# A change to a kernel

A Trainium2 kernel in raw Bass. Each change is traced through the code before it is run; then its result is given, and at the end why.

## The inputs

The reference program's inputs, by name, type and shape:

~~~text
x: float32 [4, 512, 512]
ctx_512: float32 [4, 512, 128]
L0_xattn_W0: float32 [8, 128, 64]
L0_xattn_a_self0: float32 [8, 64]
L0_xattn_a_neigh0: float32 [8, 64]
L0_xattn_b0: float32 [8, 64]
L0_xattn_W1: float32 [8, 512, 64]
L0_xattn_a_self1: float32 [8, 64]
L0_xattn_a_neigh1: float32 [8, 64]
L0_xattn_b1: float32 [8, 64]
L0_ffn_gate_w: float32 [64, 512]
L0_ffn_gate_up_proj: float32 [64, 512, 384]
L0_ffn_down_proj: float32 [64, 192, 512]
L0_ffn_shared_gate_w: float32 [384, 512]
L0_ffn_shared_up_w: float32 [384, 512]
L0_ffn_shared_down_w: float32 [512, 384]
~~~

## The kernel

This version passes the check below. Parts that the changes do not touch are left out, as marked.

~~~python
from contextlib import ExitStack
import concourse.bass as bass
import concourse.mybir as mybir
F32 = mybir.dt.float32
U32 = mybir.dt.uint32
I32 = mybir.dt.int32
F16 = mybir.dt.float16
ALU = mybir.AluOpType
ACT = mybir.ActivationFunctionType
AX_X = mybir.AxisListType.X
P = 128
B, N, D = 4, 512, 512
FIN, H, O = 128, 8, 64
T = B * N
NT = T // P
TB = N // P
KC = D // P
E, TOPK, CAP = 64, 6, 128
I = 192
# ... lines 20 to 44 left out
def allocate(nc, ctx, k):
    def sb(name, shape, dt=F32):
        return ctx.enter_context(nc.sbuf_tensor(name, shape, dt))
    k.x = sb("x", [P, NT, D])
# ... lines 49 to 54 left out
    k.mhalf = sb("mhalf", [P, NT])
    k.mv = sb("mv", [P, NT, 2])
    k.rstd = sb("rstd", [P, NT])
# ... lines 58 to 65 left out
    k.token = sb("token", [P, NT])
    k.psum = [ctx.enter_context(nc.psum_tensor(f"bank{i}", [P, 512], F32)) for i in range(8)]
def main_block(nc, k, a):
    with ExitStack() as ctx:
        def sb(name, shape, dt=F32):
            return ctx.enter_context(nc.sbuf_tensor(name, shape, dt))
        def sem(name):
            return ctx.enter_context(nc.semaphore(name))
        with ExitStack() as early:
            def er(name, shape, dt=F32):
                return early.enter_context(nc.sbuf_tensor(name, shape, dt))
# ... lines 77 to 82 left out
        top = sb("top", [P, NT, 8])
        top_ix = sb("top_ix", [P, NT, 8], U32)
        node = sb("node", [P, NT], U32)
        node2 = sb("node2", [P, NT], U32)
        sumsq = sb("sumsq", [P, NT])
        gap = sb("gap", [P, NT])
# ... lines 89 to 97 left out
        token_i = sb("token_i", [P, NT], I32)
# ... lines 99 to 107 left out
        with ExitStack() as first:
            def at(name, shape, dt=F32):
                return first.enter_context(nc.sbuf_tensor(name, shape, dt))
# ... lines 111 to 120 left out
            with ExitStack() as early:
                nodes = early.enter_context(nc.sbuf_tensor("nodes", [P, NT, FIN], F32))
# ... lines 123 to 137 left out
            sel = at("sel", [P, NT, E], F16)
            seen = at("seen", [P, B, E], F16)
# ... lines 140 to 145 left out
            rest = at("rest", [P, E], F16)
            resttok = at("resttok", [P, E], F16)
            rhi = at("rhi", [P, E], F16)
            rlo = at("rlo", [P, E], F16)
            rows = at("rows", [P, 2, TB, D])
        gu_w = sb("gu_w", [P, U, KC, 2 * I])
        dn_w = sb("dn_w", [IH, U, 2, D])
        shid1 = sb("shid1", [P, SC, N])
        gxT = sb("gxT", [P, 2, KC, P])
        eg = sb("eg", [P, I])
        hid = sb("hid", [P, 2, IH])
        hidT = sb("hidT", [IH, 2, 2, P])
        gx = sb("gx", [P, GX, ROW])
        y = sb("y", [P, YB, D])
        shid = [shid0, shid1]
        nodes_in = [sem(f"nodes_in{b}") for b in range(B)]
        x_in = [sem(f"x_in{b}") for b in range(B)]
        w0_in, b0_in, small_in, w1_in, b1_in, raw_in = (sem(s) for s in ("w0_in", "b0_in", "small_in", "w1_in", "b1_in", "raw_in"))
        consts, vch, pch = sem("consts"), sem("vch"), sem("pch")
        node_ready, top_ready, ix_ready = (sem(s) for s in ("node_ready", "top_ready", "ix_ready"))
        node2_in = [sem(f"node2_in{j}") for j in range(2)]
        node_stored = [sem(f"node_stored{j}") for j in range(2)]
        feat_out = [sem(f"feat_out{t}") for t in range(TB)]
        picked_in = [sem(f"picked_in{t}") for t in range(TB)]
        turn_done, turn_sb = sem("turn_done"), sem("turn_sb")
        l1_done, l1_exp, h1_ready = (sem(s) for s in ("l1_done", "l1_exp", "h1_ready"))
        l2_done, s2_ready, l2_exp, z2_ready, x2_ready = (sem(s) for s in ("l2_done", "s2_ready", "l2_exp", "z2_ready", "x2_ready"))
        absw_done, colsum_done, colsum_read = (sem(s) for s in ("absw_done", "colsum_done", "colsum_read"))
        abs_small, abs_nodes, squared, sq_ready, sq_rstd = (
            sem(s) for s in ("abs_small", "abs_nodes", "squared", "sq_ready", "sq_rstd"))
        stats_ready, stats_done = sem("stats_ready"), sem("stats_done")
        var_ready, rstd_ready, xn_ready = (sem(s) for s in ("var_ready", "rstd_ready", "xn_ready"))
        rows_out = [sem(f"rows_out{j}") for j in range(2)]
        wts_out = [sem(f"wts_out{j}") for j in range(2)]
        logits, below_ready, exp_done, rsum_ready, wts_full = (
            sem(s) for s in ("logits", "below_ready", "exp_done", "rsum_ready", "wts_full"))
        sel_ready, seen_ready, pos_done, lo_ready, onehot_ready, tbl_done = (
            sem(s) for s in ("sel_ready", "seen_ready", "pos_done", "lo_ready", "onehot_ready", "tbl_done"))
        resthot_ready, resttbl_done, cross2_ready, spare_done = (
            sem(s) for s in ("resthot_ready", "resttbl_done", "cross2_ready", "spare_done"))
        cross_ready, fin_done, table_ready = (sem(s) for s in ("cross_ready", "fin_done", "table_ready"))
        sup_done, sg_ready, shid_ready, sdn_done, x3_ready, x3_out, x2_out, sd_ready = (
            sem(s) for s in ("sup_done", "sg_ready", "shid_ready", "sdn_done", "x3_ready", "x3_out", "x2_out", "sd_ready"))
        w_in = [sem(f"ew_in{u}") for u in range(U)]
        g_in = [sem(f"eg_in{u}") for u in range(GX)]
        gT_done, gxT_ready, gu_done, eg_ready, hid_ready, hT_done, hidT_ready, dn_done, y_ready, shared_added = (
            sem(s) for s in ("egT_done", "gxT_ready", "gu_done", "eg_ready", "hid_ready",
                             "hT_done", "hidT_ready", "dn_done", "y_ready", "shared_added"))
        half_added = [sem(f"half_added{h}") for h in range(2)]
        halves_ready = sem("halves_ready")
        bank = k.psum
        L1, L2, XT = bank[1:3], bank[3:5], bank[5:7]
        LG, RPOS, RFIN, LIST = slice(0, 256), slice(256, 320), slice(320, 384), slice(384, 448)
        POS, TBL, RTB, ST = bank[0], bank[7], bank[3], bank[4]
        CS = (bank[0], bank[7])
        UP = bank[1:3]
        GT, GU, HT, DN = bank[5:7], (bank[0], bank[7]), bank[3], bank[4]
        wt = []
        for c in range(KC):
            wt.append(([gate_raw[:, :].rearrange("e (p c) -> e c p", c=KC)[:, c, :]], E, k.gateT[:, c, :]))
        for c in range(KC):
            for g in range(2):
                wt.append(([raw[:, g * SC + s, :].rearrange("q (p c) -> q c p", c=KC)[:, c, :] for s in range(SC)],
                           P, k.upT[:, c, g * SI:(g + 1) * SI]))
# ... lines 210 to 226 stand in the diff
        units = 10
        spread = E - 12
        def first_unit(e):
            return min(e * units * (B - 1) // spread, units * (B - 1))
        def whole_batches(e):
            return first_unit(e) // units
# ... lines 233 to 239 stand in the diff
            def _(sp):
                def load_nodes(b):
                    sp.dma_start(nodes[:, b * TB:(b + 1) * TB, :],
                                 a["ctx"][b * N:(b + 1) * N, :].rearrange("(p t) f -> p t f", t=TB)).then_inc(nodes_in[b], 16)
                def load_x(b):
                    sp.dma_start(k.x[:, b * TB:(b + 1) * TB, :],
                                 a["x"][b].rearrange("(p t) d -> p t d", t=TB)).then_inc(x_in[b], 16)
                def store_node(b):
                    sp.wait_ge(node_ready, b + 1)
                    sp.dma_start(a[f"node_dram{b}"].rearrange("(p t) u -> p (t u)", t=TB),
                                 node[:, b * TB:(b + 1) * TB]).then_inc(node_stored[b % 2], 16)
                def store_feat(n):
                    b, t = n // TB, n % TB
                    sp.wait_ge(z2_ready, n + 1)
                    sp.dma_start(a[f"feat_dram{b}"].rearrange("(p t) d -> p t d", t=TB)[:, t, :], feat[:, t, :]).then_inc(feat_out[t], 16)
                def store_x2(b):
                    sp.wait_ge(x2_ready, (b + 1) * TB)
                    sp.dma_start(a["out"][b * N:(b + 1) * N, :].rearrange("(p t) d -> p t d", t=TB),
                                 k.x[:, b * TB:(b + 1) * TB, :]).then_inc(x2_out, 16)
                def load_expert(e):
                    u = e % U
                    for h in range(2):
                        sp.dma_start(gu_w[:, u, 2 * h:2 * h + 2, :],
                                     a["gate_up"][e].rearrange("(p c) n -> p c n", c=KC)[:, 2 * h:2 * h + 2, :]).then_inc(w_in[u], 16)
                    for j in range(2):
                        sp.dma_start(dn_w[:, u, j, :], a["down"][e].rearrange("(p j) n -> p j n", j=2)[:, j, :]).then_inc(w_in[u], 16)
                load_nodes(0)
                sp.dma_start(w0[:].rearrange("f (h o) -> f h o", h=H),
                             a["W0"].rearrange("h f o -> f h o")).then_inc(w0_in, 16)
                sp.dma_start(w1[:].rearrange("p h c o -> p h (c o)"),
# ... lines 270 to 287 stand in the diff
                        store_node(node_after[n])
                store_x2(1)
                store_x2(2)
                sp.wait_ge(l2_exp, NT)
                sp.wait_ge(z2_ready, NT)
                sp.wait_ge(x2_ready, NT)
                sp.wait_ge(abs_nodes, 2)
                load_expert(0)
                store_x2(3)
                for e in range(1, U):
                    load_expert(e)
                sp.wait_ge(x3_ready, TB)
                sp.dma_start(a["out"][0:N, :].rearrange("(p t) d -> p t d", t=TB), k.x[:, 0:TB, :]).then_inc(x3_out, 16)
                for e in range(U, E):
                    sp.wait_ge(dn_done, e - U + 1)
                    load_expert(e)
            @block.gpsimd
            def _(pool):
# ... lines 306 to 316 left out
                nc.gpsimd.iota(token_i[:], pattern=[[N, B], [1, TB]], base=1, channel_multiplier=TB)
# ... lines 318 to 325 left out
                nc.gpsimd.tensor_copy(k.token[:], token_i[:])
                nc.gpsimd.affine_select(out=k.tri[:], in_=k.tri[:], compare_op=ALU.is_gt, fill=0.0,
                                        base=0, pattern=[[1, P]], channel_multiplier=-1)
                nc.gpsimd.affine_select(out=k.strict[:], in_=k.strict[:], compare_op=ALU.is_gt, fill=0.0,
                                        base=0, pattern=[[1, P]], channel_multiplier=-1)
                nc.gpsimd.affine_select(out=k.upto[:], in_=k.upto[:], compare_op=ALU.is_ge, fill=0.0,
                                        base=0, pattern=[[1, P]], channel_multiplier=-1)
                nc.gpsimd.memset(k.pick_a[:, mid], 1.0)
                count(nc.gpsimd.memset(k.pick_z[:, mid], 1.0))
                nc.gpsimd.affine_select(out=k.tri[:], in_=k.tri[:], compare_op=ALU.not_equal, fill=1.0 / (2 * SLO) - 0.5,
                                        base=0, pattern=[[1, P]], channel_multiplier=-1)
                nc.gpsimd.affine_select(out=k.pick_a[:, mid], in_=k.pick_a[:, mid], compare_op=ALU.is_ge, fill=0.0,
                                        base=0, pattern=[[-8, SHI]], channel_multiplier=1)
                count(nc.gpsimd.affine_select(out=k.pick_z[:, mid], in_=k.pick_z[:, mid], compare_op=ALU.is_ge, fill=0.0,
                                              base=-8 * (SHI - 1), pattern=[[8, SHI]], channel_multiplier=1))
                nc.gpsimd.affine_select(out=k.pick_a[:, mid], in_=k.pick_a[:, mid], compare_op=ALU.is_ge, fill=0.0,
                                        base=7, pattern=[[8, SHI]], channel_multiplier=-1)
                count(nc.gpsimd.affine_select(out=k.pick_z[:, mid], in_=k.pick_z[:, mid], compare_op=ALU.is_ge, fill=0.0,
                                              base=8 * (SHI - 1) + 7, pattern=[[-8, SHI]], channel_multiplier=-1))
                pool.sem_inc(consts, 1)
                def node_of_node(b):
                    pool.wait_ge(node_stored[b % 2], 16 * (b // 2 + 1))
                    for t in range(b * TB, (b + 1) * TB):
                        pool.indirect_dma_start(
                            node2[:, t:t + 1], None, a[f"node_dram{b}"],
                            bass.IndirectOffsetOnAxis(ap=node[:, t:t + 1], axis=0)).then_inc(node2_in[b % 2], 16)
                def pick(b):
                    pool.wait_ge(node2_in[b % 2], 16 * TB * (b // 2 + 1))
                    for t in range(TB):
                        pool.wait_ge(feat_out[t], 16 * (b + 1))
                    if b:
                        pool.wait_ge(x2_ready, b * TB)
                    for t in range(TB):
                        pool.indirect_dma_start(
                            picked[:, t, :], None, a[f"feat_dram{b}"],
                            bass.IndirectOffsetOnAxis(ap=node2[:, b * TB + t:b * TB + t + 1], axis=0)).then_inc(picked_in[t], 16)
                def add(b):
                    for t in range(TB):
                        n = b * TB + t
                        pool.wait_ge(picked_in[t], 16 * (b + 1))
                        pool.wait_ge(squared, n + 1)
                        nc.gpsimd.tensor_tensor(k.x[:, n, :], k.x[:, n, :], picked[:, t, :], ALU.add).then_inc(x2_ready, 1)
                def scale(b):
# ... lines 369 to 445 left out
                pool.wait_ge(x2_out, 16 * (B - 1))
# ... lines 447 to 462 left out
                pool.wait_ge(shared_added, 16 * (B - 1))
            @block.tensor
            def _(pe):
# ... lines 466 to 469 left out
                def nodes_turn(b):
                    pe.wait_ge(nodes_in[b], 16)
                    to = begin_turn(("nodes", b))
                    for t in range(TB):
                        last = nc.tensor.transpose(to[:, t * P:(t + 1) * P], nodes[:, b * TB + t, :], k.ident[:])
                    last.then_inc(turn_done, 1)
                def weight_turn(j):
                    parts, r, dst = wt[j]
                    if j == 0:
                        pe.wait_ge(raw_in, 64)
                    to = begin_turn(("wt", j))
# ... lines 481 to 483 left out
                def xn_turn(n):
                    pe.wait_ge(xn_ready, n + 1)
                    to = begin_turn(("xn", n))
                    for c in range(KC):
                        last = nc.tensor.transpose(to[:, c * P:(c + 1) * P], rows[:, (n // TB) % 2, n % TB, c * P:(c + 1) * P],
                                                   k.ident[:])
                    last.then_inc(turn_done, 1)
                def first_layer(b, c):
                    m = b * KC + c
                    if c == 0:
                        pe.wait_ge(turn_sb, turn[("nodes", b)] + 1)
                    if m >= 2:
                        pe.wait_ge(l1_exp, m - 1)
                    nc.tensor.matmul(L1[c % 2][:], w0[:].rearrange("f (p c) -> f c p", c=KC)[:, c, :], ctxT[:, b % 2, :],
                                     start=True, stop=True).then_inc(l1_done, 1)
                def second_layer(b, t):
                    n = b * TB + t
                    if n >= 2:
                        pe.wait_ge(s2_ready, n - 1)
                    if n == 0:
                        pe.wait_ge(w1_in, 16)
                    for c in range(KC):
                        if t == 0:
                            pe.wait_ge(h1_ready, b * KC + c + 1)
                        last = nc.tensor.matmul(L2[t % 2][:], h1T[:, b % 2, c, t * P:(t + 1) * P], w1[:, :, c, :],
                                                start=(c == 0), stop=(c == KC - 1))
                    last.then_inc(l2_done, 1)
                def gate(b):
                    pe.wait_ge(turn_sb, turn[("xn", b * TB + TB - 1)] + 1)
                    to = begin_turn(("lg", b))
# ... lines 514 to 517 left out
                def turn_logits(b):
                    pe.wait_ge(turn_sb, turn[("lg", b)] + 1)
# ... lines 520 to 526 left out
                def place(b):
                    pe.wait_ge(sel_ready, b + 1)
                    if b:
                        pe.wait_ge(seen_ready, b)
                    else:
                        nc.tensor.matmul(POS[:, RPOS], k.tri[:], rest[:], start=True, stop=True)
                    mine = sel[:, b * TB:(b + 1) * TB, :]
                    last = nc.tensor.matmul(POS[:, LG], k.tri[:], mine.rearrange("p t e -> p (t e)"), start=True, stop=False)
                    if b:
                        last = nc.tensor.matmul(POS[:, LG], k.eighth[:],
                                                seen[:, b:b + 1, :].broadcast_to([P, TB, E]), start=False, stop=False)
                    for t in range(TB - 1):
                        nc.tensor.matmul(POS[:, (t + 1) * E:TB * E], k.upto[:],
                                         mine[:, t:t + 1, :].broadcast_to([P, TB - 1 - t, E]), start=False, stop=False)
                    for t in range(1, TB):
                        last = nc.tensor.matmul(POS[:, 0:t * E], k.strict[:],
                                                mine[:, t:t + 1, :].broadcast_to([P, t, E]), start=False, stop=(t == TB - 1))
                    last.then_inc(pos_done, 1)
                def invert(b):
# ... lines 546 to 548 left out
                    for t in range(TB):
                        for g in range(EG):
                            last = nc.tensor.matmul(TBL[:, g * 64:(g + 1) * 64], ones_hi[:, t, g].rearrange("p a e -> p (a e)"),
                                                    ones_lo[:, t, :, g * 8:(g + 1) * 8],
                                                    start=(b == 0 and t == 0 and g == 0), stop=(b == B - 1 and t == TB - 1),
                                                    skip_group_check=True)
                    last.then_inc(tbl_done, 1)
                def invert_rest():
                    pe.wait_ge(resthot_ready, 1)
                    pe.wait_ge(s2_ready, NT)
# ... lines 559 to 567 left out
                def half_up(b, s, g):
# ... lines 569 to 576 left out
                    else:
                        pe.wait_ge(l1_exp, NT)
# ... lines 579 to 595 left out
                def unit(u):
                    b, r = u // units, u % units
                    if r < 2 * SC:
                        half_up(b, r // 2, r % 2)
                    else:
                        shared_down(b, r - 2 * SC)
# ... lines 602 to 604 left out
                for c in range(KC):
                    first_layer(0, c)
                nodes_turn(1)
                for n in range(NT):
                    b, t = n // TB, n % TB
                    if b + 1 < B:
                        first_layer(b + 1, t)
                    if t == TB - 1 and b + 2 < B:
                        nodes_turn(b + 2)
                    second_layer(b, t)
                    for j in wt_of(n):
                        weight_turn(j)
                    if n == 2 * TB - 1:
                        pe.wait_ge(absw_done, KC + 1)
                        pe.wait_ge(consts, 2)
                        nc.tensor.matmul(CS[0][0:1, :], k.eighth[:, 0:1], absw0[:], start=True, stop=True)
                        for c in range(KC):
                            last = nc.tensor.matmul(CS[1][0:1, :], k.eighth[:, 0:1], absw1[:, :, c, :], start=(c == 0), stop=(c == KC - 1))
# ... lines 623 to 637 stand in the diff
                    xn_turn(2 * TB + t)
                gate(2)
                turn_logits(2)
                unit(1)
                invert(1)
                invert_rest()
                pe.wait_ge(cross2_ready, 1)
                pe.wait_ge(sel_ready, 3)
                collect(RFIN, cross2, k.pick_z, lambda lo_: lo_).then_inc(spare_done, 1)
                place(2)
                for t in range(TB):
                    xn_turn(3 * TB + t)
                gate(3)
                turn_logits(3)
                unit(2)
                invert(2)
                place(3)
                unit(3)
# ... lines 656 to 665 left out
                for u in range(4, units):
                    unit(u)
# ... lines 668 to 684 left out
                for e in range(E):
# ... lines 686 to 695 left out
                    for u in range(first_unit(e), first_unit(e + 1)):
                        unit(units + u)
# ... lines 698 to 706 left out
            def _(act):
# ... lines 708 to 710 left out
                def copy_nodes(b):
                    if b >= 2:
                        act.wait_ge(l1_done, (b - 1) * KC)
                    evict(("nodes", b), ctxT[:, b % 2, :], lambda src: src[:])
                def copy_weight(j):
                    parts, r, dst = wt[j]
                    evict(("wt", j), dst, lambda src: src[:, 0:r * len(parts)])
                def copy_xn(n):
                    if n == 0:
                        act.wait_ge(colsum_done, 1)
                    evict(("xn", n), xnT[:, :, n * P:(n + 1) * P], lambda src: src[:].rearrange("p (c q) -> p c q", c=KC))
                def copy_logits(b):
                    if b:
                        act.wait_ge(logits, b)
                    evict(("lg", b), lgT[:], lambda src: src[0:E, :])
                def first_layer(b, c):
                    m = b * KC + c
                    act.wait_ge(l1_done, m + 1)
                    if m >= 2:
                        act.wait_ge(h1_ready, m - 1)
                    if b >= 2 and c == 0:
                        act.wait_ge(l2_done, (b - 1) * TB)
                    nc.scalar.activation(ex1[:, c % 2, :], L1[c % 2][:], ACT.Exp, bias=b0t[:, c:c + 1])
                    nc.scalar.activation(h1T[:, b % 2, c, :], L1[c % 2][:], ACT.Relu,
                                         bias=b0t[:, c:c + 1]).then_inc(l1_exp, 1)
                def second_layer(b, t):
                    n = b * TB + t
                    act.wait_ge(s2_ready, n + 1)
                    if n >= 2:
                        act.wait_ge(z2_ready, n - 1)
                    nc.scalar.activation(ex2[:, t % 2, :], s2[:, t % 2, :], ACT.Exp)
                    if b:
                        act.wait_ge(feat_out[t], 16 * b)
                    nc.scalar.activation(feat[:, t, :], s2[:, t % 2, :], ACT.Relu).then_inc(l2_exp, 1)
                def squares(n):
                    act.wait_ge(x_in[n // TB], 16)
                    if n >= 2:
                        act.wait_ge(squared, n - 1)
                    nc.scalar.activation(square[:, n % 2, :], k.x[:, n, :], ACT.Square, accum_out=sumsq[:, n:n + 1]).then_inc(squared, 1)
                def norm(n):
                    b, t = n // TB, n % TB
                    if t == 0:
                        act.wait_ge(rstd_ready, b + 1)
                        if b >= 2:
                            act.wait_ge(rows_out[b % 2], 16)
                    nc.scalar.activation(rows[:, b % 2, t, :].rearrange("q (c p) -> q p c", c=KC),
                                         k.x[:, n, :].rearrange("q (p c) -> q p c", c=KC), ACT.Identity,
                                         scale=k.rstd[:, n:n + 1], bias=shift[:, b % 2, t:t + 1]).then_inc(xn_ready, 1)
# ... lines 759 to 768 left out
                    last.then_inc(exp_done, 1)
                def silu(b, s):
                    m = b * SC + s
                    act.wait_ge(sup_done, 2 * m + 1)
                    if m >= 2:
                        act.wait_ge(shid_ready, m - 1)
                    nc.scalar.activation(sg[:, m % 2, :], UP[0][:], ACT.Silu).then_inc(sg_ready, 1)
                def keep_shared(b, t):
                    n = b * TB + t
                    act.wait_ge(sdn_done, n + 1)
                    if t == 0:
                        act.wait_ge(x2_out, 16 * (B - 1))
                    nc.scalar.activation(k.x[:, n, :], UP[t % 2][:], ACT.Copy).then_inc(sd_ready, 1)
                act.dma_start(b0t[:], a["b0"].rearrange("h o -> (h o)").rearrange("(p c) -> p c", c=KC)).then_inc(b0_in, 16)
                act.dma_start(b1bc[:], a["b1"].rearrange("h o -> (h o)").rearrange("(u d) -> u d", u=1)
                              .broadcast_to([P, H * O])).then_inc(b1_in, 16)
                copy_nodes(0)
                act.wait_ge(b0_in, 16)
# ... lines 787 to 833 stand in the diff
                gate_exp(1)
                act.wait_ge(squared, NT)
                silu(0, 0)
# ... lines 837 to 843 stand in the diff
                for j in range(4):
                    nc.scalar.activation(small[:, j, :], small[:, j, :], ACT.Abs,
                                         accum_out=bounds[:, 3 + j:4 + j]).then_inc(abs_small, 1)
                nc.scalar.activation(small[:, 4, :], small[:, 4, :], ACT.Abs).then_inc(abs_small, 1)
                gate_exp(3)
                silu(0, 2)
                def unit(u):
                    b, r = u // units, u % units
                    if r < 2 * SC:
                        if r % 2 == 0:
                            silu(b, r // 2)
                    else:
                        keep_shared(b, r - 2 * SC)
                def gx_copy(e):
                    act.wait_ge(gT_done, e + 1)
                    if e >= 2:
                        act.wait_ge(gu_done, e - 1)
                    nc.scalar.activation(gxT[:, e % 2, :, :].rearrange("p c q -> p (c q)"), GT[e % 2][:],
                                         ACT.Copy).then_inc(gxT_ready, 1)
                gx_copy(0)
                for e in range(E):
# ... lines 865 to 870 left out
                    for u in range(first_unit(e), first_unit(e + 1)):
                        unit(units + u)
            @block.vector
            def _(dve):
# ... lines 875 to 879 left out
                def first_layer(b, c):
                    m = b * KC + c
                    dve.wait_ge(l1_exp, m + 1)
                    nc.vector.scalar_tensor_tensor(h1T[:, b % 2, c, :], ex1[:, c % 2, :], -1.0,
                                                   h1T[:, b % 2, c, :], ALU.add, ALU.min).then_inc(h1_ready, 1)
                def elu2(n):
                    t = n % TB
                    dve.wait_ge(l2_exp, n + 1)
                    nc.vector.scalar_tensor_tensor(feat[:, t, :], ex2[:, t % 2, :], -1.0, feat[:, t, :],
                                                   ALU.add, ALU.min).then_inc(z2_ready, 1)
                def largest(n):
                    if n % TB == 0:
                        dve.wait_ge(x_in[n // TB], 16)
                    nc.vector.max(top[:, n, :], k.x[:, n, :]).then_inc(top_ready, 1)
                    dve.wait_ge(top_ready, n + 1)
                    nc.vector.max_index(top_ix[:, n, :], top[:, n, :], k.x[:, n, :]).then_inc(ix_ready, 1)
                    if n % TB == TB - 1:
                        b = n // TB
                        here = slice(b * TB, (b + 1) * TB)
                        dve.wait_ge(ix_ready, n + 1)
# ... lines 900 to 917 stand in the diff
                        last = nc.vector.bn_stats(bn[:, t, :], k.x[:, b * TB + t, :])
                    link(last)
                    scale_of(b)
                def scale_of(b):
                    here = slice(b * TB, (b + 1) * TB)
                    for t in range(TB):
                        last = nc.vector.bn_aggr(k.mv[:, b * TB + t, :], bn[:, t, :])
                    link(last)
                    if b:
                        dve.wait_ge(rstd_ready, b)
                    nc.vector.tensor_scalar(negmean[:], k.mv[:, here, 0], -1.0, None, ALU.mult)
                    nc.vector.tensor_scalar(k.rstd[:, here], k.mv[:, here, 1], EPS, None, ALU.add).then_inc(var_ready, 1)
                def add_last():
                    b = B - 1
                    for t in range(TB + 1):
                        n = b * TB + t
                        if t < TB:
                            dve.wait_ge(picked_in[t], 16 * (b + 1))
# ... lines 936 to 942 left out
                def choose(b):
                    lg = POS[:, LG].rearrange("p (t e) -> p t e", t=TB)
                    mine = sel[:, b * TB:(b + 1) * TB, :]
                    dve.wait_ge(logits, b + 1)
                    link(nc.vector.tensor_reduce(topc[:], lg, AX_X, ALU.max))
                    if b:
                        dve.wait_ge(exp_done, b)
                    nc.vector.tensor_tensor(below[:], lg, topc[:].rearrange("p (t u) -> p t u", u=1).broadcast_to([P, TB, E]),
# ... lines 951 to 972 left out
                def split_high(b):
                    dve.wait_ge(pos_done, b + 1)
                    if b == 0:
                        link(nc.vector.tensor_scalar(rhi[:], POS[:, RPOS], ROUND, -ROUND, ALU.add, ALU.add))
                        nc.vector.scalar_tensor_tensor(rlo[:], rhi[:], -1.0, POS[:, RPOS], ALU.mult, ALU.add)
                    if b == 2:
                        dve.wait_ge(spare_done, 1)
                        nc.vector.tensor_copy(spare[:], POS[:, RFIN])
                    link(nc.vector.tensor_scalar(hi[:].rearrange("p t e -> p (t e)"), POS[:, LG], ROUND, -ROUND, ALU.add, ALU.add))
                    nc.vector.scalar_tensor_tensor(lo[:].rearrange("p t e -> p (t e)"), hi[:].rearrange("p t e -> p (t e)"), -1.0,
                                                   POS[:, LG], ALU.mult, ALU.add).then_inc(lo_ready, 1)
                    if b:
                        dve.wait_ge(tbl_done, b)
                    for i in range(SHI):
                        nc.vector.tensor_scalar(ones_hi[:, :, :, i, :], hi[:].rearrange("p t (g e) -> p t g e", e=8),
                                                float(i), None, ALU.is_equal)
# ... lines 989 to 1002 left out
                    nc.vector.tensor_tensor(rest_hi[:], rhi[:].rearrange("p (g u e) -> p g u e", u=1, e=8).broadcast_to([P, EG, SHI, 8]),
                                            k.digit[:].rearrange("p (v a u) -> p v a u", v=1, u=1).broadcast_to([P, EG, SHI, 8]),
                                            ALU.is_equal).then_inc(resthot_ready, 1)
                def cross_of(dst, src, ready):
                    nc.vector.tensor_tensor(dst[:].rearrange("p g l e -> p (g l) e"), src[:].rearrange("p (x e) -> p x e", e=8),
                                            k.same_e[:].rearrange("p (u e) -> p u e", u=1).broadcast_to([P, 64, 8]),
                                            ALU.mult).then_inc(ready, 1)
                def shared_up(b, s):
                    m = b * SC + s
                    dve.wait_ge(sup_done, 2 * m + 2)
                    dve.wait_ge(sg_ready, m + 1)
                    if s == 0 and b >= 2:
                        dve.wait_ge(sdn_done, (b - 1) * TB)
                    nc.vector.tensor_tensor(shid[b % 2][:, s, :], UP[1][:], sg[:, m % 2, :], ALU.mult).then_inc(shid_ready, 1)
                def shared_down(t):
                    dve.wait_ge(sdn_done, t + 1)
                    nc.vector.tensor_tensor(k.x[:, t, :], UP[t % 2][:], k.x[:, t, :], ALU.add).then_inc(x3_ready, 1)
                for c in range(KC):
# ... lines 1021 to 1047 stand in the diff
                split_high(1)
                split_low(1)
                add_last()
                split_rest()
                shared_up(0, 0)
                choose(2)
                dve.wait_ge(resttbl_done, 1)
                cross_of(cross2, RTB, cross2_ready)
                split_high(2)
                split_low(2)
                choose(3)
                dve.wait_ge(squared, NT)
                nc.vector.tensor_scalar(sumsq[:], sumsq[:], 1.0 / D, EPS, ALU.mult, ALU.add).then_inc(sq_ready, 1)
                split_high(3)
                split_low(3)
                dve.wait_ge(abs_small, 5)
                nc.vector.tensor_tensor(bounds[:, 0:1], bounds[:, 3:4], bounds[:, 4:5], ALU.add)
                nc.vector.tensor_tensor(bounds[:, 1:2], bounds[:, 5:6], bounds[:, 6:7], ALU.add)
                nc.vector.tensor_reduce(bounds[:, 2:3], small[:, 4, :], AX_X, ALU.max)
                link(nc.vector.tensor_tensor(gap[:], top[:, :, 0], top[:, :, 1], ALU.subtract))
                dve.wait_ge(tbl_done, B)
# ... lines 1069 to 1106 left out
                def unit(u):
                    b, r = u // units, u % units
                    if r < 2 * SC and r % 2:
                        shared_up(b, r // 2)
                for e in range(E):
# ... lines 1112 to 1120 left out
                    for u in range(first_unit(e), first_unit(e + 1)):
                        unit(units + u)
                scaled(E - 1)
def general_block(nc, k, a):
    with ExitStack() as ctx:
        def sb(name, shape, dt=F32):
            return ctx.enter_context(nc.sbuf_tensor(name, shape, dt))
# ... lines 1128 to 1222 left out
        with nc.Fori(0, B) as b:
# ... lines 1224 to 1252 left out
def general_experts(nc, k, a):
    with ExitStack() as ctx:
        def sb(name, shape, dt=F32):
            return ctx.enter_context(nc.sbuf_tensor(name, shape, dt))
# ... lines 1257 to 1260 left out
        xn = sb("ge_xn", [P, KC, P])
# ... lines 1262 to 1272 left out
        wts = sb("ge_wts", [P, NT, E])
# ... lines 1274 to 1304 left out
        with nc.Fori(0, NT) as n:
            stage(vector=lambda: nc.vector.tensor_copy(y[:], k.x[:, bass.ds(n, 1), :].rearrange("q u d -> q (u d)")))
            stage(vector=lambda: nc.vector.tensor_scalar(
                xn[:], y[:].rearrange("q (p c) -> q c p", c=KC),
                k.mv[:, bass.ds(n, 1), 0], k.rstd[:, bass.ds(n, 1)], ALU.subtract, ALU.mult))
            stage(tensor=lambda: [nc.tensor.transpose(bank[0][:, c * P:(c + 1) * P], xn[:, c, :], k.ident[:]) for c in range(KC)])
# ... lines 1311 to 1332 left out
        with nc.Fori(0, NT) as n:
# ... lines 1334 to 1342 left out
        with nc.Fori(0, E) as e:
# ... lines 1344 to 1349 left out
            with nc.Fori(0, NT) as n:
# ... lines 1351 to 1362 left out
        def store(sp):
            for b in range(B):
                sp.dma_start(a["out"][b * N:(b + 1) * N, :].rearrange("(t p) d -> p t d", p=P),
                             k.x[:, b * TB:(b + 1) * TB, :]).then_inc(stored, 16)
            sp.wait_ge(stored, 16 * B)
# ... lines 1368 to 1383 left out
def kernel(**inputs):
# ... lines 1385 to 1396 left out
    for b in range(B):
# ... lines 1398 to 1402 left out
    return r.results[0]["out"].reshape(B, N, D)
~~~

## The check

Each version is built for the chip and then run in the instruction-level simulator with its race detector on. The run must end, and the outputs must be finite and agree with the reference within bounds. A version can fail by a data race, a semaphore race, a deadlock, NaN or inf, wrong values, a read of memory that it has not written, or a refusal by the build. The simulator fills memory that was never written with NaN and refuses most reads of bytes that still belong to an earlier tile.

## Change 1, to the kernel above

~~~diff
--- before.py
+++ after.py
@@ -210,17 +210,17 @@
         for s in range(SC):
             wt.append(([raw_down[:, c, s * P:(s + 1) * P] for c in range(KC)], P, k.downT[:, s, :]))
         def wt_of(n):
-            return range(3 * (n - TB), 3 * (n - TB) + 3) if TB <= n <= 2 * TB else ()
-        xn_of = {9: (0,), 10: (1, 2), 11: (3,), 14: (4, 5), 15: (6, 7)}
+            return range(2 * (n - 2), min(2 * (n - 2) + 2, len(wt))) if 2 <= n < 2 + (len(wt) + 1) // 2 else ()
+        xn_of = {10: (0,), 11: (1, 2), 12: (3,), 15: (4, 5)}
         order = [("nodes", 0), ("nodes", 1)]
         for n in range(NT):
             if n % TB == TB - 1 and n // TB + 2 < B:
                 order.append(("nodes", n // TB + 2))
             order += [("wt", j) for j in wt_of(n)]
             order += [("xn", m) for m in xn_of.get(n, ())]
-            if n == 12:
+            if n == 13:
                 order.append(("lg", 0))
-        order.append(("lg", 1))
+        order += [("xn", 6), ("xn", 7), ("lg", 1)]
         order += [("xn", m) for m in range(2 * TB, 3 * TB)] + [("lg", 2)]
         order += [("xn", m) for m in range(3 * TB, 4 * TB)] + [("lg", 3)]
         turn = {what: at_ for at_, what in enumerate(order)}
@@ -233,7 +233,7 @@
         def shared_before(e):
             return whole_batches(e - 2) if e >= 2 else 0
         halves = a["out"].rearrange("t (h d) -> (t h) d", h=2)
-        node_after = {0: 1, 4: 2, 8: 3}
+        node_after = {3: 2, 7: 3}
         ahead = [4, 6, 8, 9, 10, 11, 12, 13, 14, 15, 16] + [NT] * 6
         with nc.Block() as block:
             @block.sync
@@ -270,18 +270,19 @@
                              a["W1"].rearrange("h (p c) o -> p h (c o)", c=KC)).then_inc(w1_in, 16)
                 load_nodes(1)
                 load_x(0)
+                load_nodes(2)
                 load_x(1)
-                load_nodes(2)
-                load_x(2)
-                load_nodes(3)
-                load_x(3)
                 sp.dma_start(gate_raw[:], a["gate_w"]).then_inc(raw_in, 16)
                 sp.dma_start(raw[:, 0:SC, :], a["sh_gate"].rearrange("(s p) d -> p s d", p=P)).then_inc(raw_in, 16)
                 sp.dma_start(raw[:, SC:2 * SC, :], a["sh_up"].rearrange("(s p) d -> p s d", p=P)).then_inc(raw_in, 16)
+                load_nodes(3)
+                load_x(2)
                 sp.dma_start(raw_down[:], a["sh_down"].rearrange("(c p) s -> p c s", p=P)).then_inc(raw_in, 16)
+                load_x(3)
                 for j, name in enumerate(("a_self0", "a_neigh0", "a_self1", "a_neigh1", "b0")):
                     sp.dma_start(small[:, j, :], a[name]).then_inc(small_in, 16)
                 store_node(0)
+                store_node(1)
                 for n in range(NT):
                     store_feat(n)
                     if n in node_after:
@@ -623,15 +624,16 @@
                         last.then_inc(colsum_done, 1)
                     for m in xn_of.get(n, ()):
                         xn_turn(m)
-                    if n == 12:
+                    if n == 13:
                         gate(0)
-                    if n == 13:
+                    if n == 14:
                         turn_logits(0)
-                    if n == 14:
-                        place(0)
+                xn_turn(6)
+                xn_turn(7)
+                place(0)
                 gate(1)
+                unit(0)
                 turn_logits(1)
-                unit(0)
                 invert(0)
                 place(1)
                 for t in range(TB):
@@ -787,47 +789,51 @@
                 for c in range(KC):
                     first_layer(0, c)
                 copy_nodes(1)
-                for n in range(NT):
+                for n in range(NT + 1):
                     b, t = n // TB, n % TB
                     if b + 1 < B:
                         first_layer(b + 1, t)
+                    for j in wt_of(n - 1):
+                        copy_weight(j)
+                    for m in xn_of.get(n - 1, ()):
+                        copy_xn(m)
+                    if n - 1 == 13:
+                        copy_logits(0)
                     if t == TB - 1 and b + 2 < B:
                         copy_nodes(b + 2)
-                    second_layer(b, t)
-                    for j in wt_of(n):
-                        copy_weight(j)
-                    squares(n)
+                    if n:
+                        second_layer((n - 1) // TB, (n - 1) % TB)
+                    if n < NT:
+                        squares(n)
                     if b == 0:
                         if t == 0:
                             nc.scalar.activation(absw0[:], w0[:], ACT.Abs).then_inc(absw_done, 1)
                             act.wait_ge(w1_in, 16)
                         nc.scalar.activation(absw1[:, 2 * t:2 * t + 2], w1[:, 2 * t:2 * t + 2], ACT.Abs).then_inc(absw_done, 1)
-                    if n == 8:
+                    if n == 9:
                         norm(0)
-                    if n == 9:
+                    if n == 10:
                         norm(1)
                         norm(2)
-                    if n == 10:
+                    if n == 11:
                         norm(3)
-                    for m in xn_of.get(n, ()):
-                        copy_xn(m)
-                    if n == 11:
+                    if n == 12:
+                        nc.scalar.activation(nodes[:], nodes[:], ACT.Abs).then_inc(abs_nodes, 1)
+                    if n == 13:
                         store_rows(0)
-                        nc.scalar.activation(nodes[:], nodes[:], ACT.Abs).then_inc(abs_nodes, 1)
-                    if n == 12:
-                        copy_logits(0)
-                    if n in (13, 14):
-                        norm(2 * n - 22)
-                        norm(2 * n - 21)
+                    if n in (14, 15):
+                        norm(2 * n - 24)
+                        norm(2 * n - 23)
+                copy_xn(6)
+                copy_xn(7)
+                copy_logits(1)
                 store_rows(1)
                 gate_exp(0)
-                copy_logits(1)
                 def turned(b):
                     for t in range(TB):
                         copy_xn(b * TB + t)
+                    copy_logits(b)
                     store_rows(b)
-                    if b == 2:
-                        copy_logits(2)
                 for t in range(TB):
                     norm(2 * TB + t)
                 turned(2)
@@ -837,7 +843,6 @@
                 for t in range(TB):
                     norm(3 * TB + t)
                 turned(3)
-                copy_logits(3)
                 gate_exp(2)
                 silu(0, 1)
                 act.wait_ge(small_in, 80)
@@ -900,18 +905,12 @@
                         nc.vector.tensor_copy(node[:, here], top_ix[:, here, 0]).then_inc(node_ready, 1)
                 def second_layer(n):
                     b, t = n // TB, n % TB
-                    if b + 1 < B:
-                        first_layer(b + 1, t)
                     dve.wait_ge(l2_done, n + 1)
                     if n >= 2:
                         dve.wait_ge(l2_exp, n - 1)
                     else:
                         dve.wait_ge(b1_in, 16)
                     nc.vector.tensor_tensor(s2[:, t % 2, :], L2[t % 2][:], b1bc[:], ALU.add).then_inc(s2_ready, 1)
-                    if n:
-                        elu2(n - 1)
-                    for j in range(ahead[n], ahead[n + 1]):
-                        largest(j)
                 def moments(b):
                     dve.wait_ge(x2_ready, (b + 1) * TB)
                     for t in range(TB):
@@ -1021,27 +1020,35 @@
                     first_layer(0, c)
                     largest(c)
                 for n in range(NT):
-                    second_layer(n)
+                    b, t = n // TB, n % TB
+                    if n >= 2:
+                        elu2(n - 2)
+                    if b + 1 < B:
+                        first_layer(b + 1, t)
+                    for j in range(ahead[n], ahead[n + 1]):
+                        largest(j)
                     if n == 2 * TB - 2:
                         dve.wait_ge(consts, 2)
                         nc.vector.memset(key[:], 1.0)
                         nc.vector.tensor_reduce(k.same_e[:], k.ident[:].rearrange("p (a e) -> p e a", e=8), AX_X, ALU.add)
-                    if n == 2 * TB:
+                    if n == 8:
+                        moments(0)
+                    if n == 10:
                         dve.wait_ge(colsum_done, 1)
                         for j in range(2):
                             nc.vector.tensor_reduce(f[:, j:j + 1], CS[j][0:1, :], AX_X, ALU.max).then_inc(colsum_read, 1)
-                    if n == 7:
-                        moments(0)
-                    if n == 12:
+                    if n == 13:
                         moments(1)
+                    if n == 14:
                         dve.wait_ge(abs_nodes, 1)
                         nc.vector.tensor_reduce(rowstat[:, 0:1], nodes[:].rearrange("p t f -> p (t f)"),
                                                 AX_X, ALU.max).then_inc(abs_nodes, 1)
-                    if n == 13:
+                    if n == 15:
                         choose(0)
-                    if n == 14:
-                        split_high(0)
+                    second_layer(n)
+                elu2(NT - 2)
                 elu2(NT - 1)
+                split_high(0)
                 split_low(0)
                 choose(1)
                 moments(2)
~~~

### Trace

1. The hunks, in order.
 - Turn plan: `wt_of` goes to two per n, `xn_of` moves, ("lg", 0) goes to n=13, and xn 6 and 7 go behind the loop (XT banks 5/6, `turn_done`, `turn_sb`).
 - `node_after` becomes {3: 2, 7: 3}.
 - SP loads are reordered and `store_node(1)` goes ahead of the features.
 - PE: `gate(0)` at 13, `turn_logits(0)` at 14, xn 6/7 and `place(0)` after the loop, `unit(0)` before `turn_logits(1)`.
 - ACT: the loop has 17 trips, with evictions and `second_layer` one trip behind. Norms, the nodes Abs, `store_rows` and the logits copies move.
 - `turned` copies logits before storing rows.
 - DVE: `second_layer` is stripped. `elu2` runs two behind. Moments, the colsum read, the nodes maximum, `choose(0)` and `split_high(0)` move.

2. Does `wt_of` cover every weight? `units = 10` equals 2*SC+TB, so SC=3 and `len(wt)` is 4+8+3=15. The bound is n < 2+8, so n=2 gives 0,1; n=5 gives 6,7; n=8 gives 12,13; n=9 gives `range(14, 15)`. All 15 are there, once each.

3. Do PE, ACT and the plan agree on turn order?
 - Plan: nodes 0,1; wt 0,1; nodes 2; wt 2,3; and so on to wt 8,9; nodes 3; wt 10,11; 12,13; 14; xn 0; 1,2; 3; lg 0; xn 4,5; 6,7; lg 1.
 - PE emits `nodes_turn(b + 2)` before the weights of n, then xn, then `gate(0)` at 13, and after the loop xn 6, xn 7, `gate(1)`. This matches.
 - ACT trip 3 copies wt 0,1 (`wt_of(2)`), then nodes 2. Trip 4 copies wt 2,3. Trip 7 copies wt 8,9, then nodes 3. Trips 11 to 14 copy xn 0; xn 1,2; xn 3; lg 0. Trip 16 copies xn 4,5, and then come 6, 7, lg 1.
 - `wt_of(-1)` is empty. The totals are unchanged, so the later GT use keeps its parity.

4. Can the two-bank turn ring block? At PE n=3 the nodes-2 turn needs wt 0 evicted. ACT trip 3 does that after `first_layer(1, 3)`, which PE issued before `nodes_turn(2)`. wt 3 needs nodes 2 evicted, and `copy_nodes(2)` waits `l1_done` 4, long met. PE n=7 has the same shape: wt 11 needs nodes 3, copied in trip 7 before `second_layer(6)`. At PE n=9, wt 14 needs wt 12, copied in trip 9. At PE n=10, xn 0 needs `xn_ready` 1 from trip 9. The body of `begin_turn` is left out, but a depth of two works with every trip.

5. Do DVE and ACT cross-block? DVE trip n waits `l2_exp` n-1 through `elu2(n - 2)`; ACT trip n-1 supplies it. DVE's `first_layer(b + 1, t)` needs ACT's first action of trip n. ACT's `second_layer(n-1)` in trip n waits `s2_ready` n, from DVE trip n-1, and `z2_ready` n-2, from `elu2(n - 3)` in DVE trip n-1. PE's `second_layer(n)` waits `s2_ready` n-1, from DVE trip n-2. Trip 16 needs `s2_ready` 16 from DVE trip 15, which follows `choose(0)`.

6. Does `choose(0)` block that? It waits `logits` 1, from PE n=14, which needs lg 0 copied. ACT trip 14 does this before its own `second_layer(13)`. `gate(0)` needs xn 3, copied in trip 13 after `norm(3)` in trip 11. `gate_exp(0)` came after the loop in the old code too, while `choose(0)` stood inside it, so the left-out part of `choose` cannot depend on it. `place(0)` then feeds `split_high(0)`, now behind the last `second_layer`.

7. Do the node stores block SP? The `ahead` values put `largest(4..7)` in DVE trips 0 and 1, so `store_node(1)` gets `node_ready` 2 without needing any feature store. `store_node(2)` needs `largest(11)` in trip 5, where `elu2(3)` asks only for `l2_exp` 4. `feat_out[0]` 16 comes from `store_feat(0)`, queued before it. `store_node(3)` follows `store_feat(7)` and needs `largest(15)`, trip 9, the trip that also does `elu2(7)`. `node_stored[0]` is still shared by batches 0 and 2 with SP issuing both without a completion wait, as before the change. The printed lines add no new wait value.

8. Do the moments block? `moments(0)` in DVE trip 8 waits `x2_ready` 4. That needs `feat_out[3]` 16 (`elu2(3)`, trip 5) and `squared` 4 (ACT trip 3). `moments(1)` in trip 13 needs `z2_ready` 8 (trip 9), `squared` 8 and the batch-1 node chain. ACT `norm(0)` in trip 9 and `norm(4)` in trip 14 follow these. The norm indices 2*14-24=4 and 2*15-24=6 are right.

9. Buffers and banks. L1 reuse waits `l1_exp`, L2 waits `s2_ready`, and s2 is overwritten only after `l2_exp` n-1. ex1 is held by `h1_ready` and ex2 by `z2_ready`. `copy_nodes(2)` rewrites ctxT half 0 after `l1_done` 4. `unit(0)` writes UP[0], bank 1, after `l1_exp` NT; it needs nothing from `turn_logits(1)` on the printed lines. The CS banks are read by DVE in trip 10, and `turn_logits(0)` reaches bank 0 at PE n=14. The wait between them is in left-out lines; `colsum_read` counts the same 2. The Trainium skill's PSUM page says different engines must be kept apart by bank and quadrant, so the order `place(0)`, `pos_done`, `split_high(0)`, later `turn_logits(1)`, matters. The printed half holds.

10. Does `nodes` stay safe? Abs is in ACT trip 12, the DVE maximum in trip 14 behind `abs_nodes` 1, and `sel`, which may share its bytes because `early` is closed first, is written in trip 15. All nodes turns were evicted by trip 7.

11. Do `rows` reuse raw weight bytes? Before the change, ACT copied weights 12 to 14 and then ran `norm(0)` in one trip. Now `norm(0)` is in trip 9 and wt 14 is evicted in trip 10, so PE may still transpose `raw_down` while ACT writes `rows[:, 0, 0, :]`. Nothing printed orders the two. A fault needs those 2 KiB to lie on `raw_down`. The allocations at lines 111 to 137 are left out, so overlap cannot be shown. `norm(1)` onwards follows the copy of weight 14. The absolute weights are covered, since copying wt 12 implies PE passed the column sums at n=7.

12. Tail. `raw_in` still sums to 64 and is waited only at 64. ACT copies lg 1 before `gate_exp(0)`, needing `logits` 1 and `gate(1)`, which follows `place(0)`; no cycle. In `turned(3)`, lg 3 needs `logits` 3 from PE `turn_logits(2)`, already fed by lg 2. Expert loads keep their four waits.

13. Weighing: turn order, counts and waits all close. The riskiest new access is `norm(0)` writing `rows` beside weight turn 14, closed only if `raw_down` lies elsewhere than the first `rows` slice; every other raw part is evicted by trip 9. The forecast is a pass, with a data race as the remaining chance.

Verdict before the run: it passes the check (chance of passing: 69 in 100).

### Result

The version failed with a semaphore race.

~~~text
SemaphoreRace: SP (I-84) increments semaphore 122:node_stored0 from 16 to 32 and is not ordered after Pool (I-476)'s wait for it >= 16, which can be met by SP (I-72) (incremented it to 16) and also by this update: on hardware the wait may pass after either.
~~~

## Trying a fix

The message says that SP's I-84 raises node_stored0 from 16 to 32 unordered against Pool I-476, whose wait for 16 counts SP's I-72. These are store_node(2), node_of_node(0) and store_node(0). The old {4: 2} put store_node(2) behind store_feat(4). That store waits z2_ready 5, hence l2_exp 5, and ACT had waited feat_out[0] 16 first: store_feat(0), issued after store_node(0), had completed. The line `node_after = {3: 2, 7: 3}` needs only z2_ready 4 and node_ready 3, and neither passes through that wait. Increments of both node stores may mix across DMA engines. A repair must complete the earlier store on the semaphore before reissuing. A wait inside store_node does so directly, keeps the new schedule, and covers store_node(3) on node_stored[1] too.

~~~diff
--- before.py
+++ after.py
@@ -247,4 +247,6 @@
                 def store_node(b):
                     sp.wait_ge(node_ready, b + 1)
+                    if b >= 2:
+                        sp.wait_ge(node_stored[b % 2], 16 * (b // 2))
                     sp.dma_start(a[f"node_dram{b}"].rearrange("(p t) u -> p (t u)", t=TB),
                                  node[:, b * TB:(b + 1) * TB]).then_inc(node_stored[b % 2], 16)
~~~

For b of 2 and 3 the wait is for 16, supplied solely by stores 0 and 1, already issued. The next increment is therefore ordered after the one Pool counted, and the wait depends on no compute engine, so no cycle arises. Counts and space stay unchanged. The remaining risk is a hidden fault: norm(0) writes rows in trip 9 while weight turn 14 may still read raw_down, whose placement is left out. A pass is somewhat more likely. Chance of passing: 70 in 100.

The patched version passed the check.

The pass confirms that a wait in `store_node` closes the reported race; the patched version was not run on a chip. The patch cures it, giving up any overlap of node stores 0 and 2. For store 3 the wait is spare. "A repair must complete the earlier store" is too strong: `4: 2` or a semaphore per batch would also supply the order or remove the sharing, by the printed lines; neither is shown run here.

## Why change 1 failed

For a wait for at least a count, an uncounted increment is safe when it is ordered after the wait or after the increments that the wait counted. The old cover was of the second kind and never passed through Pool. By the Trainium skill's DMA page an increment lands after every earlier write of its SDMA engine; both transfers span 128 partitions, likely k = 16. That the checker credited this is likely, not run.

The printed lines also gave that cover through `node_ready`, in two ways. `largest(11)` ran after DVE's `first_layer(2, 1)`, which needs `l1_exp` 10, and ACT gave that after its n=4 `second_layer` and the wait there. It also ran after `elu2(4)`, which needs `l2_exp` 5 from that same `second_layer`. ACT's one-trip delay removed the first way, and moving `elu2` to two behind removed the second, since only `elu2(3)` now comes before `largest(11)`. So `3: 2` is only part of what set the fault off.

A chip could be harmed too: the DMA page describes two in-flight DMAs on one semaphore filling each other's count, so Pool could gather from `node_dram0` before it has landed.

The trace in hindsight. Step 7 went wrong: "`node_stored[0]` is still shared by batches 0 and 2 with SP issuing both without a completion wait, as before the change." It assumed that nothing had protected the pair before, although an indirect completion wait did. Following both of the store's waits, `z2_ready` and `node_ready`, back to ACT in the old and the new order would have shown the loss, which took the move to `3: 2`, the later place of ACT's `second_layer` and the later place of DVE's `elu2` together. Step 13 repeats the error in saying that "counts and waits all close", and its forecast left out a semaphore race. Step 7's line that no new wait value is added is true and beside the point.

On the same reading, `7: 3` keeps its cover without the patch: `store_feat(7)` depends on `feat_out[3]` reaching 16, and `store_feat(3)` is queued behind `store_node(1)`.

Step 11's pair, `norm(0)` beside weight turn 14, stands unchanged in the patched version, and the check did not object there. The pass shows nothing about the chip.

To carry over. When a DMA that shares a semaphore with an earlier DMA moves ahead in its queue, or the engines that feed its waits are reordered, trace every wait it used to sit behind. Find the one that implied that the earlier DMA had completed, or that the wait counting it had passed, and see that one such path is left. Here a move by a single feature store, together with the later places of ACT's `second_layer` and DVE's `elu2`, dropped them all.
